# A change to a kernel

A Trainium2 kernel in raw Bass. Each change is traced through the code before it is run; then its result is given, and at the end why.

## The inputs

From the reference program:

~~~python
kernel_name = 'mk_lm_tower_d2_tok_ids2048_r4_48239a'
~~~

The reference program's inputs, by name, type and shape:

~~~text
x: int32 [8, 256]
L0_tok_Wq: float32 [4, 512, 128]
L0_tok_Wk: float32 [4, 512, 128]
L0_attn_Wr: float32 [2048, 512]
L0_attn_Wk: float32 [2048, 512]
L0_attn_Wv: float32 [2048, 512]
L0_attn_Wo: float32 [512, 2048]
L0_attn_time_decay: float32 [16, 128]
L0_attn_time_first: float32 [16, 128]
L0_attn_time_mix_k: float32 [1, 1, 512]
L0_attn_time_mix_v: float32 [1, 1, 512]
L0_attn_time_mix_r: float32 [1, 1, 512]
L0_ffn_w1: float32 [2048, 512]
L0_ffn_b1: float32 [2048]
L0_ffn_w2: float32 [512, 2048]
L0_ffn_b2: float32 [512]
L1_attn_Wq: float32 [512, 2048]
L1_attn_Wk: float32 [512, 2048]
L1_attn_Wv: float32 [512, 2048]
L1_attn_Wo: float32 [2048, 512]
L1_ffn_lut: float32 [16]
L1_ffn_gate_idx: int32 [1376, 512]
L1_ffn_up_idx: int32 [1376, 512]
L1_ffn_down_idx: int32 [512, 1376]
~~~

## The kernel

This version passes the check below. Parts that the changes do not touch are left out, as marked.

~~~python
from contextlib import ExitStack
import concourse.bass as bass
from concourse import mybir
ALU = mybir.AluOpType
ACT = mybir.ActivationFunctionType
AX = mybir.AxisListType
F32 = mybir.dt.float32
F16 = mybir.dt.float16
BF16 = mybir.dt.bfloat16
I32 = mybir.dt.int32
I16 = mybir.dt.int16
P = 128
B, S, D = 8, 256, 512
KT = D // P
NTOK = B * S
NT = NTOK // P
CH = 512
NC = NTOK // CH
TPC = CH // P
LAYERS = 4
HEADS = 16
FF = 2048
GLU = 1376
PW = 2048
# ... lines 25 to 29 left out
M_GROUPS = HEADS // 4
# ... lines 31 to 54 left out
def build(nc, a):
    with ExitStack() as ctx:
        def sb(name, shape, dt):
            return ctx.enter_context(nc.sbuf_tensor(name, shape, dt))
        def sem(name):
            return ctx.enter_context(nc.semaphore(name))
# ... lines 61 to 70 left out
        stat = sb("stat", [P, TPC, 6], F32)
# ... lines 72 to 80 left out
        ps = ctx.enter_context(nc.psum_tensor("ps", [P, 8, 512], F32))
# ... lines 82 to 89 left out
        tokT = [act_T(0), act_T(1)]
# ... lines 91 to 100 left out
        stg_full = [sem(f"stg_full{i}") for i in range(2)]
        consts_in, rest_in, b2_in = (sem(x) for x in (
            "consts_in", "rest_in", "b2_in"))
        w_ready, tw_hi, pet_in = (sem(x) for x in (
            "w_ready", "tw_hi", "pet_in"))
        setup_done, abs_done, wsum_ps, scale_done, b2_added = (sem(x) for x in (
            "setup_done", "abs_done", "wsum_ps", "scale_done", "b2_added"))
        dve_chain, act_chain, pool_chain, dec_chain = (sem(x) for x in (
            "dve_chain", "act_chain", "pool_chain", "dec_chain"))
        enc32, enc_hi, enc_lo, row32, row_hi, row_lo = (sem(x) for x in (
            "enc32", "enc_hi", "enc_lo", "row32", "row_hi", "row_lo"))
        ew_ps, ew_hi, ew_lo, p1_hi, p1_lo = (sem(x) for x in (
            "ew_ps", "ew_hi", "ew_lo", "p1_hi", "p1_lo"))
        pt_ps, pt_hi, pt_lo, pr_ps, pr_hi, pr_lo = (sem(x) for x in (
            "pt_ps", "pt_hi", "pt_lo", "pr_ps", "pr_hi", "pr_lo"))
        q_ps, k_ps, q_hi, k_hi, q_split, k_split = (sem(x) for x in (
            "q_ps", "k_ps", "q_hi", "k_hi", "q_split", "k_split"))
        scored, masked, row_max, exps, inv_sum, probs = (sem(x) for x in (
            "scored", "masked", "row_max", "exps", "inv_sum", "probs"))
        pT_ps, pT_hi, pT_split = (sem(x) for x in (
            "pT_ps", "pT_hi", "pT_split"))
        to_ps, to_free = (sem(x) for x in (
            "to_ps", "to_free"))
        ln_stat, ln_rstd, ln_x_ready, ln_T, ln_hi, ln_done = (sem(x) for x in (
            "ln_stat", "ln_rstd", "ln_x_ready", "ln_T", "ln_hi", "ln_done"))
        mix_tmp, mix_y, mix_hi, mix_lo = (sem(x) for x in (
            "mix_tmp", "mix_y", "mix_hi", "mix_lo"))
        r_ps, k2_ps, v_ps = (sem(x) for x in (
            "r_ps", "k2_ps", "v_ps"))
        r_sb, k_sb, kv_sb, scan_done, s_sb, o32_sb, o_hi, o_lo = (sem(x) for x in (
            "r_sb", "k_sb", "kv_sb", "scan_done", "s_sb", "o32_sb", "o_hi", "o_lo"))
        rw_hi, rw_lo, rw_out, rw_acc = (sem(x) for x in (
            "rw_hi", "rw_lo", "rw_out", "rw_acc"))
        rw_stored = [sem(f"rw_stored{i}") for i in range(2)]
        rw32_in = [sem(f"rw32_in{i}") for i in range(2)]
        rw_in = [sem(f"rw_in{i}") for i in range(4)]
        wo_ps, wo_acc = (sem(x) for x in (
            "wo_ps", "wo_acc"))
        idx_in, dec_out = (sem(x) for x in (
            "idx_in", "dec_out"))
        gidx_in, gdec_mask, gdec_leaf, gdec_done = (sem(x) for x in (
# ... lines 142 to 149 stand in the diff
            "ga_ps", "up_ps", "silu_sb", "prod_sb", "gl_hi", "gl_lo"))
        out_sem, tick = (sem(x) for x in (
            "out_sem", "tick"))
        te, ve, se, ge = nc.tensor, nc.vector, nc.scalar, nc.gpsimd
# ... lines 154 to 156 left out
        def weight_slot(stage, g):
            if stage == "ffn":
                return wa[:, g * 4096:g * 4096 + 4096]
            b_slot = planes[:, 2:4, :].rearrange("p a b -> p (a b)")
            return b_slot if g % 2 == 0 else wa[:, :]
        def halves(slot, piece, n=PW):
            at = piece * 2 * PW
            return [slot[:, at:at + n], slot[:, at + PW:at + PW + n]]
        def pe_project(u, bank, done, w, x, between=None):
            for kt in range(KT):
                if kt == 1 and between is not None:
                    between()
                for n, (i, j) in enumerate(PASSES):
                    mm = te.matmul(ps[:, bank, :], w(i, kt), x(j, kt), start=(kt == 0 and n == 0),
                                   stop=(kt == KT - 1 and n == 2))
            mm.then_inc(done, 1)
        def pe_scores(pe, u):
            pe.wait_ge(q_split, u + 1)
            pe.wait_ge(k_split, u + 1)
            for b in range(2):
# ... lines 177 to 181 left out
                for n, (i, j) in enumerate(PASSES):
                    mm = te.matmul(second, qs[i][:, t0 + P:t0 + S], ks[j][:, t0:t0 + S], start=(n == 0), stop=(n == 2))
            mm.then_inc(scored, 1)
        def pe_transpose_probs(pe, u):
            pe.wait_ge(probs, u + 1)
            for b in range(2):
                for i in range(3):
                    at = b * 384 + i * P
                    mm = te.transpose(ps[:, 4 + b, i * P:i * P + P], prob[:, at:at + P], ident[:, :])
            mm.then_inc(pT_ps, 1)
        def act_q(act, u):
            act.wait_ge(q_ps, u + 1)
            se.activation(qs[0], ps[:, 0, :], ACT.Copy, scale=SCALE).then_inc(q_hi, 1)
        def act_k(act, u):
            act.wait_ge(k_ps, u + 1)
            se.activation(ks[0], ps[:, 1, :], ACT.Copy).then_inc(k_hi, 1)
        def dve_q(dve, u):
            dve.wait_ge(q_hi, u + 1)
            ve.scalar_tensor_tensor(qs[1], ps[:, 0, :], SCALE, qs[0], ALU.mult, ALU.subtract).then_inc(q_split, 1)
        def dve_k(dve, u):
            dve.wait_ge(k_hi, u + 1)
            ve.tensor_tensor(ks[1], ps[:, 1, :], ks[0], ALU.subtract).then_inc(k_split, 1)
        def dve_max(dve, u):
            dve.wait_ge(scored, u + 1)
            mask = causal.rearrange("p (b k) -> p b k", b=1).to_broadcast([P, 2, P])
            for x in (ps[:, 2, 0:S].rearrange("p (b k) -> p b k", b=2), ps[:, 3, :].rearrange("p (b k) -> p b k", b=2)[:, :, P:S]):
                ins = ve.tensor_tensor(x, x, mask, ALU.add)
            ins.then_inc(masked, 1)
            dve.wait_ge(masked, u + 1)
            ve.tensor_reduce(nmax[:, 0:2], ps[:, 2, 0:S].rearrange("p (b k) -> p b k", b=2), AX.X, ALU.max, negate=True)
            ve.tensor_reduce(nmax[:, 2:4], ps[:, 3, :].rearrange("p (b k) -> p b k", b=2), AX.X, ALU.max, negate=True).then_inc(row_max, 1)
# ... lines 213 to 231 left out
        def act_pT(act, u):
            act.wait_ge(pT_ps, u + 1)
            se.activation(pT[0].rearrange("p (b k) -> p b k", b=2), pT_view, ACT.Copy).then_inc(pT_hi, 1)
        def dve_pT(dve, u):
            dve.wait_ge(pT_hi, u + 1)
            ve.tensor_tensor(pT[1].rearrange("p (b k) -> p b k", b=2), pT_view,
                             pT[0].rearrange("p (b k) -> p b k", b=2), ALU.subtract).then_inc(pT_split, 1)
# ... lines 239 to 245 left out
        TOK_W = wa[:, 8192:16384].rearrange("p (i l q k d) -> p i l q k d", i=2, l=LAYERS, q=2, k=KT)
# ... lines 247 to 264 left out
        def tok_project(pe, u):
# ... lines 266 to 277 left out
            for q, done in ((0, q_ps), (1, k_ps)):
                for b in range(2):
# ... lines 280 to 282 left out
                    for n, (i, j) in enumerate(PASSES):
                        mm = te.matmul(ps[:, q, b * S + P:b * S + S], ew_tile(l, i, c * TPC + 2 * b + 1)[:, q * P:q * P + P],
                                       p_cols(j, c, b)[:, S:384], start=False, stop=(n == 2))
                mm.then_inc(done, 1)
        def tok_ew(pe, u, b):
            l, c = TOK[u]
            k = nth(l, c, (0, 1, 2)) - 1
            if b == 0:
# ... lines 291 to 294 left out
                if u > LN_UNIT:
                    pe.wait_ge(ln_done, TPC)
# ... lines 297 to 300 left out
            for z in range(2):
                tt = c * TPC + 2 * b + z
                for kt in range(KT):
                    for n, (i, j) in enumerate(PASSES):
                        mm = te.matmul(ps[:, 6 + b, z * S:z * S + S].rearrange("p (q d) -> p q d", q=2),
                                       tokT[j][:, kt, tt * P:tt * P + P], TOK_W[:, i, l + 1, :, kt, :],
                                       start=(kt == 0 and n == 0), stop=(kt == KT - 1 and n == 2))
            mm.then_inc(ew_ps, 1)
        def tok_pt(pe, u):
# ... lines 310 to 315 left out
            for b in range(2):
# ... lines 317 to 321 left out
                for n, (x, y) in enumerate(PASSES):
                    mm = te.matmul(at[:, S:384], p_rows(x, c, b)[:, S:384], pT[y][:, t0 + S:t0 + 384], start=(n == 0), stop=(n == 2))
            mm.then_inc(pt_ps, 1)
        def tok_pr(pe, u):
            l, c = TOK[u]
            for b in range(2):
# ... lines 328 to 333 left out
                for n, (x, y) in enumerate(PASSES):
                    mm = te.matmul(at[:, 0:P], pT[y][:, t0:t0 + P], p_rows(x, c, b)[:, 0:P], start=(n == 0), stop=(n == 2))
            mm.then_inc(pr_ps, 1)
        TOK_OUT = [1, 3, 0, 2]
        def tok_out(pe, c):
            u = OUT_AT[c]
            if c == 0:
                pe.wait_ge(row_lo, NT)
            if c > 1:
                pe.wait_ge(ln_done, TPC)
# ... lines 344 to 346 left out
            for n, i in enumerate(TOK_OUT):
# ... lines 348 to 352 left out
                for z, (kk, at) in enumerate(terms):
                    for m, (x, y) in enumerate(PASSES):
                        mm = te.matmul(ps[:, 6 + n % 2, :], p_cols(y, c, b)[:, at:at + P], encR(x, kk),
                                       start=(z == 0 and m == 0), stop=(z == len(terms) - 1 and m == 2))
                mm.then_inc(to_ps, 1)
        def ln_x(e):
            if 4 <= e < 16:
                return middle(*((0, 2), (0, 3), (1, 0), (1, 1))[e % 4]).rearrange("p (k t) -> p k t", k=2)
            if e < 44:
                x = planes[:, (0 if e < 4 else 4) + e % 4 // 2, :].bitcast(F32).rearrange("p (k t) -> p k t", k=KT)
                at = (CH if e < 4 else 0) // 2
# ... lines 364 to 372 stand in the diff
        def ln_dve_chunk(dve, f, c, chain):
# ... lines 374 to 379 stand in the diff
            ve.tensor_scalar(rstd[:, c * TPC:c * TPC + TPC], mv[:, c * TPC:c * TPC + TPC, 1], EPS, None, ALU.add).then_inc(ln_stat, 1)
        def ln_pool_chunk(pool, f, c):
            pool.wait_ge(ln_stat, 4 * f + c + 1)
            r = rstd[:, c * TPC:c * TPC + TPC]
            ge.tensor_tensor(r, r, half[:, :], ALU.pow).then_inc(ln_rstd, 1)
        def ln_dve_x(dve, f, c, j):
            e = 16 * f + 4 * c + j
            tt = c * TPC + j
            if j == 0:
                dve.wait_ge(ln_rstd, 4 * f + c + 1)
            if e >= 4:
                dve.wait_ge(ln_T, e - 3)
            ve.tensor_scalar(ln_x(e), h[:, tt, :].rearrange("p (k t) -> p k t", k=2), mv[:, tt, 0:1], rstd[:, tt:tt + 1], ALU.subtract,
                             ALU.mult).then_inc(ln_x_ready, 1)
# ... lines 394 to 401 stand in the diff
        def ln_act(act, f, c, j):
            e = 16 * f + 4 * c + j
            tt = c * TPC + j
            act.wait_ge(ln_T, e + 1)
            src = ln_bank(e).rearrange("p (k t) -> p k t", k=KT)
            se.activation(tokT[0][:, :, tt * P:tt * P + P], src, ACT.Copy).then_inc(ln_hi, 1)
        def ln_dve_lo(dve, f, c, j):
            e = 16 * f + 4 * c + j
            tt = c * TPC + j
            dve.wait_ge(ln_hi, e + 1 - 16)
            src = ln_bank(e).rearrange("p (k t) -> p k t", k=KT)
            ve.tensor_tensor(tokT[1][:, :, tt * P:tt * P + P], src, tokT[0][:, :, tt * P:tt * P + P],
                             ALU.subtract).then_inc(ln_done, 1)
        def ln_chunk(eng, part, f, c):
            for j in range(TPC):
                part(eng, f, c, j)
        def last_pair(eng, p, pairs):
            return eng.If(p > pairs - 2)
        def first_pair(eng, p):
            return eng.If(p < 1)
        O_GL = 0
        def out_tile(pe, n, bank, pairs):
            pe.wait_ge(wo_acc, n + 1)
            for m, (x, y) in enumerate(pairs):
                mm = te.matmul(ps[:, bank, :], x, y, start=(m == 0), stop=(m == len(pairs) - 1))
            mm.then_inc(wo_ps, 1)
        def accumulate(dve, n, bank, tt):
            dve.wait_ge(wo_ps, n + 5)
            ve.tensor_tensor(h[:, tt, :], ps[:, bank, :], h[:, tt, :], ALU.add).then_inc(wo_acc, 1)
# ... lines 431 to 475 left out
        MO_PAIRS = M_GROUPS // 2
# ... lines 477 to 491 left out
        def rw_pe_proj(pe, c, n):
# ... lines 493 to 498 left out
            for what, done, free in ((0, r_ps, r_sb), (1, k2_ps, k_sb), (2, v_ps, kv_sb)):
                if t > 0:
                    pe.wait_ge(free, t)
                for kt in range(KT):
                    for z, (i, j) in enumerate(PASSES):
                        mm = te.matmul(ps[:, what, :], rw_w(q, what, i, kt, m), mix[what][j][:, kt, at:at + CH],
                                       start=(kt == 0 and z == 0), stop=(kt == KT - 1 and z == 2))
                mm.then_inc(done, 1)
        def rw_pe_out(pe, c, n):
# ... lines 508 to 511 left out
            for j in range(TPC):
                for z, (x, y) in enumerate(PASSES):
                    mm = te.matmul(ps[:, 4 + j, :], oT[t % 4][x][:, j * P:j * P + P], rw_wo(q, y, m),
                                   start=(n == 0 and z == 0), stop=(n == HEADS - 1 and z == 2))
            mm.then_inc(rw_out, 1)
# ... lines 517 to 526 left out
        def rw_act(act, c, n):
# ... lines 528 to 531 left out
            se.activation(r_buf, ps[:, 0, :], ACT.Sigmoid).then_inc(r_sb, 1)
# ... lines 533 to 535 left out
            se.activation(k_buf, ps[:, 1, :], ACT.Copy).then_inc(k_sb, 1)
# ... lines 537 to 539 left out
            se.activation(oT[t % 4][0], o_buf, ACT.Copy).then_inc(o_hi, 1)
# ... lines 541 to 571 left out
        def rw_dve_lo(dve, t):
            dve.wait_ge(o_hi, t + 1)
            ve.tensor_tensor(oT[t % 4][1], o_buf, oT[t % 4][0], ALU.subtract).then_inc(o_lo, 1)
        def rw_dve_acc(dve, c):
            dve.wait_ge(rw_out, HEADS * (c + 1))
            for j in range(TPC):
# ... lines 578 to 585 stand in the diff
            i = 0
            for c in range(NC):
                for n in range(HEADS):
# ... lines 589 to 591 left out
                    if c < NC - 1:
                        if n == 2:
                            ln_dve_chunk(dve, 0, c + 1, chain)
                        if n == 3:
                            ln_chunk(dve, ln_dve_x, 0, c + 1)
                        if 8 <= n < 8 + KT:
                            mix_dve(dve, c + 1, n - 8)
                    if (c, n) in LN_FF:
                        f1 = LN_FF.index((c, n))
                        dve.wait_ge(rw_acc, TPC * (f1 + 1))
                        ln_dve_chunk(dve, 1, f1, chain)
                    if c == NC - 1:
                        if n >= 4:
                            ln_dve_lo(dve, 1, (n - 4) // TPC, (n - 4) % TPC)
# ... lines 606 to 683 left out
        def gdec_pool_split(pool, b):
# ... lines 685 to 690 left out
            ge.tensor_tensor(lo, x, hi, ALU.subtract).then_inc(gfree, 1)
        def split(pool, k, before, dst, nth, n=PW):
# ... lines 693 to 697 left out
            for x in range(0, n, CH):
                ins = ge.tensor_tensor(dst[1][:, x:x + CH], stg[:, k, x:x + CH], dst[0][:, x:x + CH], ALU.subtract)
            ins.then_inc(w_ready, 1)
        f32_buf = [w32(i * 512, 512) for i in range(2)]
        NF = NC * HEADS
        FF_LAG, FF_BUF = 4, 6
        gT = [[w16(1024 + (n * 2 + i) * 256, 512) for i in range(2)] for n in range(FF_BUF)]
        magic = 1.5 * 2.0 ** 23
        def ff_pe_proj(pe, t):
            c, k = t // HEADS, t % HEADS
            g, m = k // 4, k % 4
            slot = weight_slot("ffn", g)
            if c == 0 and m == 0:
                pe.wait_ge(w_ready, WR_FF + 2 * g + 1)
            if k == 0:
                pe.wait_ge(ln_done, 16 + 4 * (c + 1))
            if t < 3:
                pe.wait_ge((r_sb, k_sb, kv_sb)[t], NC * HEADS)
            else:
                pe.wait_ge(g32, t - 2)
            for kt in range(KT):
                at = kt * CH + m * P
                for x in range(2):
                    mm = te.matmul(ps[:, t % 3, :], slot[:, at:at + P], tokT[x][:, kt, c * CH:c * CH + CH],
                                   start=(kt == 0 and x == 0), stop=(kt == KT - 1 and x == 1))
            mm.then_inc(h_ps, 1)
        def ff_pe_out(pe, t):
            c, k = t // HEADS, t % HEADS
            g, m = k // 4, k % 4
            slot = weight_slot("ffn", g)
            if c == 0 and m == 0:
# ... lines 729 to 741 stand in the diff
            if t == 0:
                act.wait_ge(o_lo, NC * HEADS)
            elif t > 1:
                act.wait_ge(g_lo, t - 1)
            se.activation(f32_buf[t % 2], ps[:, t % 3, :], ACT.Gelu, bias=par[:, C_B1 + t % HEADS:C_B1 + t % HEADS + 1]).then_inc(g32, 1)
            act.wait_ge(g32, t + 1)
            if t >= FF_BUF:
                act.wait_ge(ff_out, t - FF_BUF + 1)
            se.activation(gT[t % FF_BUF][0], f32_buf[t % 2], ACT.Copy).then_inc(g_hi, 1)
        def ff_dve(dve, t):
# ... lines 752 to 760 stand in the diff
            if tt == 0:
                dve.wait_ge(b2_in, 16)
            x = h[:, tt, :].rearrange("p (k t) -> p k t", k=2)
            ve.tensor_tensor(x, x, b2row, ALU.add).then_inc(b2_added, 1)
        def ff_ln(t):
            c, k = t // HEADS, t % HEADS
# ... lines 767 to 769 left out
        def ff_pe(pe):
            for t in range(NF):
                ff_pe_proj(pe, t)
                if t < 2:
                    rw_pe_out(pe, NC - 1, HEADS - 2 + t)
                if t >= FF_LAG:
                    ff_pe_out(pe, t - FF_LAG)
                if ff_ln(t):
                    ln_pe(pe, *ff_ln(t))
            ff_pe_out(pe, NF - FF_LAG)
            pe.wait_ge(g32, NF)
# ... lines 781 to 787 stand in the diff
                ff_act(act, t)
                if ff_ln(t):
                    ln_act(act, *ff_ln(t))
        def ff_dve_all(dve, chain):
            i = DEC_BLOCKS - len(FF_DEC)
            for t in range(NF):
                c, k = t // HEADS, t % HEADS
# ... lines 795 to 797 left out
                if c > 0 and k == FF_LAG - 1:
                    ff_dve_acc(dve, c - 1)
                if k == 4:
# ... lines 801 to 803 left out
                    else:
                        dve.wait_ge(ff_acc, TPC * c)
                    ln_dve_chunk(dve, f, x, chain)
# ... lines 807 to 832 left out
        MU = LAYERS * NC
        vT = [[planes[:, 4, (q * 2 + i) * 2048:(q * 2 + i) * 2048 + 2048].rearrange("p (t d) -> p t d", t=TPC) for i in range(2)] for q in range(2)]
        oH = [[[planes[:, 5, ((q * 4 + j) * 2 + i) * 512:((q * 4 + j) * 2 + i) * 512 + 512] for i in range(2)] for j in range(4)] for q in range(2)]
        VB, OB, FB = 7, 6, 7
        def mo_u(p, s, j):
            return p * 32 + MU + 4 * s + j
        def mo_q(pe, p, s, j, which, between=None):
            g, c = s // 4, s % 4
            slot = weight_slot("moba", g)
            u = mo_u(p, s, j)
# ... lines 843 to 860 stand in the diff
            pe.wait_ge(mo_lo, p * 32 + 4 * s)
            pe.wait_ge(mw_acc, p * 32 + 4 * s + tt + 4)
            q = (s - 1) % 2
            pairs = [(oH[q][j][x][:, tt * P:tt * P + P], halves(prev_slot, 3)[y][:, j * D:j * D + D]) for j in range(4) for x, y in PASSES]
            for z, (x, y) in enumerate(pairs):
                mm = te.matmul(ps[:, FB, :], x, y, start=(z == 0), stop=(z == len(pairs) - 1))
            mm.then_inc(mw_ps, 1)
        TAIL_BANK = [FB, 0, 1, 2]
        def mo_out_tail(pe, tt, slot):
            n = MO_PAIRS * 32
            if tt == 0:
                pe.wait_ge(mo_lo, n)
                pe.wait_ge(mw_acc, n + 4)
            pairs = [(oH[1][j][x][:, tt * P:tt * P + P], halves(slot, 3)[y][:, j * D:j * D + D]) for j in range(4) for x, y in PASSES]
            for z, (x, y) in enumerate(pairs):
                mm = te.matmul(ps[:, TAIL_BANK[tt], :], x, y, start=(z == 0), stop=(z == len(pairs) - 1))
            mm.then_inc(mw_ps, 1)
        def mo_pv(pe, p, s, j):
            u = mo_u(p, s, j)
            pe.wait_ge(pT_split, u + 1)
            for b in range(2):
                for z, (x, y) in enumerate(PASSES):
                    te.matmul(ps[:, OB, b * S:b * S + S], vT[s % 2][x][:, 2 * b, j * P:j * P + P], pT[y][:, b * 384:b * 384 + S],
                              start=(z == 0), stop=False)
                for z, (x, y) in enumerate(PASSES):
                    mm = te.matmul(ps[:, OB, b * S + P:b * S + S], vT[s % 2][x][:, 2 * b + 1, j * P:j * P + P],
                                   pT[y][:, b * 384 + S:b * 384 + 384], start=False, stop=(z == 2))
            mm.then_inc(mo_ps, 1)
        def mo_rounds(eng, body):
            with eng.Fori(0, MO_PAIRS) as p:
                for s in range(8):
                    nstep = (p, s + 1) if s < 7 else (p + 1, 0)
                    cond = None if s < 7 else p < MO_PAIRS - 1
                    for j in range(4):
                        nround = (p, s, j + 1) if j < 3 else (*nstep, 0)
# ... lines 896 to 913 stand in the diff
                    pe.wait_ge(mv_lo, p * 32 + 4 * (s + 1) + j + 1)
                else:
# ... lines 916 to 927 stand in the diff
                act_q(act, mo_u(*nround))
            with Maybe(act, scond):
                mo_act_v(act, *nstep, j)
            act_pT(act, u)
            with Maybe(act, rcond):
                act_k(act, mo_u(*nround))
# ... lines 934 to 951 stand in the diff
                mo_dve_v(dve, *nstep, j)
            dve_pT(dve, u)
            with Maybe(dve, rcond):
                dve_k(dve, mo_u(*nround))
            n = p * 32 + 4 * s + j
            dve.wait_ge(mo_hi, n + 1)
# ... lines 958 to 966 stand in the diff
        sg_buf = [w32(i * 512, 512) for i in range(2)]
        hT = [[[w16(1024 + ((q * 4 + m) * 2 + i) * 256, 512) for i in range(2)] for m in range(4)] for q in range(2)]
        def glu_halves(g, piece):
            if g < 2:
                return halves(weight_slot("glu", g), piece)
            if piece == 2:
                return [stg[:, 0, i * 1024:i * 1024 + 1024].bitcast(F16) for i in range(2)]
            slot = weight_slot("glu", 1 - piece)
            return [slot[:, 6 * PW + i * PW:7 * PW + i * PW] for i in range(2)]
        def gl_rows(g, m):
            return G_LAST if g == 2 and m == 2 else P
        def gl_pe_proj(pe, t):
# ... lines 979 to 981 left out
            elif c == 0:
                pe.wait_ge(gfree, GDEC_BLOCKS)
            for m in range(G_TILES[g]):
                n = gl_base(t) + m
                if n >= 2:
                    pe.wait_ge(prod_sb, n - 1)
                W = G_TILES[g] * P
                for piece, done in ((0, ga_ps), (1, up_ps)):
                    bank = 2 * (n % 2) + piece
                    for kt in range(KT):
                        for z, (i, j) in enumerate(PASSES):
                            at = kt * W + m * P
                            mm = te.matmul(ps[:, bank, :], glu_halves(g, piece)[i][:, at:at + P],
# ... lines 995 to 1000 stand in the diff
            for j in range(TPC):
                pairs = []
                for m in range(G_TILES[g]):
                    r = gl_rows(g, m)
                    pairs += [(hT[t % 2][m][x][0:r, j * P:j * P + P], glu_halves(g, 2)[y][0:r, m * D:m * D + D]) for x, y in PASSES]
                out_tile(pe, O_GL + 4 * t + j, 6 + j % 2, pairs)
        def gl_act(act, t):
            g, c = GL_T[t]
            for m in range(G_TILES[g]):
# ... lines 1010 to 1013 left out
                se.activation(sg_buf[n % 2], ps[:, 2 * (n % 2), :], ACT.Silu).then_inc(silu_sb, 1)
                act.wait_ge(prod_sb, n + 1)
# ... lines 1016 to 1021 stand in the diff
                n = gl_base(t) + m
                dve.wait_ge(silu_sb, n + 1)
                dve.wait_ge(up_ps, n + 1)
# ... lines 1025 to 1030 stand in the diff
            act.wait_ge(ln_T, e + 1)
            if c < 2 and j == 0:
                act.wait_ge(setup_done, c + 1)
# ... lines 1034 to 1037 left out
            se.activation(x_buf(c)[:, :, b, at:at + P], src, ACT.Copy).then_inc(ln_done, 1)
# ... lines 1039 to 1041 left out
        def mix_dve(dve, c, kt):
            def lo(x):
                dve.wait_ge(mix_hi, x + 1)
                ve.tensor_tensor(mix_dst(x, 1), mix_out(x), mix_dst(x, 0), ALU.subtract).then_inc(mix_lo, 1)
            q, x = 4 * c + kt, x_buf(c)
            if kt == 0:
                dve.wait_ge(ln_done, 4 * c + 4)
            if q >= 2:
                dve.wait_ge(mix_y, 3 * (q - 1))
            ve.tensor_tensor(mix_t(c, q % 2), x[:, kt, :, 1:257], x[:, kt, :, 0:256], ALU.subtract).then_inc(mix_tmp, 1)
# ... lines 1052 to 1062 left out
        def mix_act(act, c, kt):
            for e in range(12 * c + 3 * kt, 12 * c + 3 * kt + 3):
                act.wait_ge(mix_y, e + 1)
                se.activation(mix_dst(e, 0), mix_out(e), ACT.Copy).then_inc(mix_hi, 1)
        def rw_split_act(act, j):
            act.wait_ge(rw_stored[j % 2], 16 * (j // 2 + 1))
            for x in range(2):
                act.wait_ge(rw32_in[x], 16 * (j + 1))
                at = j % 2 * 2 * PW + x * RW_HALF
                se.activation(wa[:, at:at + RW_HALF], stg[:, 0, x * RW_HALF:x * RW_HALF + RW_HALF], ACT.Copy).then_inc(rw_hi, 1)
        def rw_split_pool(pool, j):
            at = j % 2 * 2 * PW
            for z in range(2):
                pool.wait_ge(rw_hi, 2 * j + z + 1)
                for x in range(z * RW_HALF, z * RW_HALF + RW_HALF, CH):
                    ins = ge.tensor_tensor(wa[:, at + PW + x:at + PW + x + CH], stg[:, 0, x:x + CH], wa[:, at + x:at + x + CH], ALU.subtract)
# ... lines 1079 to 1084 left out
        def tok_pe(pe):
            pe.wait_ge(w_ready, 1)
            for kt in range(KT):
                pe.wait_ge(enc_lo, kt + 1)
                for q, done in ((0, q_ps), (1, k_ps)):
                    for n, (i, j) in enumerate(PASSES):
                        mm = te.matmul(ps[:, q, :], TOK_W[:, i, 0, q, kt, :], tokT[j][:, kt, 0:CH], start=(kt == 0 and n == 0),
                                       stop=(kt == KT - 1 and n == 2))
                    if kt == KT - 1:
                        mm.then_inc(done, 1)
# ... lines 1095 to 1124 left out
        def tok_act_out(act, c):
            for n, i in enumerate(TOK_OUT):
                act.wait_ge(to_ps, TPC * c + n + 1)
                se.activation(h[:, c * TPC + i, :], ps[:, 6 + n % 2, :], ACT.Copy).then_inc(to_free, 1)
# ... lines 1129 to 1310 left out
        def _(sp):
# ... lines 1312 to 1349 left out
            def load_rw(q):
                if q < 2:
                    if q == 0:
                        sp.wait_ge(ew_ps, 2 * (MU - NC))
# ... lines 1354 to 1360 left out
                elif q == 3:
                    sp.wait_ge(to_ps, NT)
# ... lines 1363 to 1409 left out
            sp.wait_ge(rw_out, HEADS * NC)
# ... lines 1411 to 1432 left out
            for i in range(6):
                n = (G_WIDTH if i % 3 < 2 else D_WIDTH)[i // 3]
                if i == 5:
                    sp.wait_ge(mo_ps, MO_PAIRS * 32)
                    sp.wait_ge(mw_ps, 8 + MO_PAIRS * 32)
                    sp.dma_start(gdec_idx, a["glu_idx"][:, GDEC_AT:G_COLS]).then_inc(gidx_in, 16)
# ... lines 1439 to 1448 stand in the diff
                pool.wait_ge(tw_hi, i + 1)
                for x in range(0, 1024, CH):
                    ins = ge.tensor_tensor(tok_w_dst(i, 1)[:, x:x + CH], stg[:, i % 2, x:x + CH], tok_w_dst(i, 0)[:, x:x + CH], ALU.subtract)
                ins.then_inc(w_ready, 1)
            for u in range(MU):
                for r in ROWS_AT.get(u, ()):
                    pool.wait_ge(row_hi, r + 1)
                    ge.tensor_tensor(encR(1, r), tok_tmp[r % 4], encR(0, r), ALU.subtract).then_inc(row_lo, 1)
# ... lines 1457 to 1459 left out
            def ffn_piece(g, k):
                dst = weight_slot("ffn", g)[:, k * PW:k * PW + PW]
                ternary(pool, k, P_FF[k] + g, k, dst, 2 * g + k)
            def slot_free(slot):
                last = max(q for q in range(RW_UNITS) if RW_SLOT[q] == slot)
# ... lines 1465 to 1483 left out
            pool.wait_ge(rw_out, HEADS * NC)
# ... lines 1485 to 1489 left out
            pool.wait_ge(ff_out, NF)
# ... lines 1491 to 1494 left out
            def gl_w(g):
                for k in range(3):
                    i = 3 * g + k
                    n = (G_WIDTH if k < 2 else D_WIDTH)[g]
                    split(pool, i % 2, P_GL[i % 2] + i // 2, halves(weight_slot("glu", g), k, n), PC_MO + 16 + i, n)
# ... lines 1500 to 1507 left out
        def _(act):
            tok_act(act)
            se.activation(wtmp[:, :], par[:, C_DECAY:C_DECAY + HEADS], ACT.Exp).then_inc(act_chain, 1)
            act.wait_ge(act_chain, 1)
            se.activation(wdec[:, :], wtmp[:, :], ACT.Exp, scale=-1.0).then_inc(act_chain, 1)
            rw_act_all(act)
            ff_act_all(act)
# ... lines 1515 to 1531 stand in the diff
            def chain(ins):
                k[0] += 1
                ins.then_inc(dve_chain, 1)
                dve.wait_ge(dve_chain, k[0])
            ve.memset(ones, 1.0)
            ve.memset(wsum[:, :], 0.0).then_inc(wo_ps, 4)
            ve.memset(half[:, :], -0.5).then_inc(wo_acc, 2)
# ... lines 1539 to 1541 left out
            ve.memset(stat[:, :, :], 0.0).then_inc(dec_chain, 1)
            ve.memset(mv[:, :, :], 0.0).then_inc(mw_ps, 8)
            ve.memset(rstd[:, :], 0.0).then_inc(mw_acc, 8)
            def setup():
# ... lines 1546 to 1549 left out
                chain(ve.tensor_copy(tok_rows, tok_rows_i))
            dve.wait_ge(consts_in, 48)
            tok_dve(dve, chain, setup)
            dve.wait_ge(wsum_ps, 1)
            chain(ve.tensor_reduce(wsc[:, 0:2], ps[:, 7, 0:8].rearrange("p (w g) -> p w g", w=2), AX.X, ALU.add))
            chain(ve.tensor_scalar(wsc[:, 2:4], wsc[:, 0:2], 1.0 / (FF * D), 1e-8, ALU.mult, ALU.max))
            ve.reciprocal(wsc[:, 4:6], wsc[:, 2:4]).then_inc(scale_done, 1)
            dve.wait_ge(to_free, NT)
# ... lines 1558 to 1563 left out
            dve.wait_ge(act_chain, 2)
            rw_dve_all(dve, chain)
            rw_dve_lo(dve, HEADS * NC - 1)
# ... lines 1567 to 1596 stand in the diff
                    if at in (0, 2, 4):
                        gdec_dve_mask(dve, b)
                    if at in (0, 2, 5):
                        gdec_dve_leaves(dve, b)
                    if at in (1, 3, 6):
# ... lines 1602 to 1611 stand in the diff
                    gdec_step(t, 4 + j)
            for j in range(TPC):
                accumulate(dve, O_GL + 44 + j, 6 + j % 2, 12 + j)
        @block.tensor
        def _(pe):
            tok_pe(pe)
            pe.wait_ge(abs_done, 2 * F_GROUPS)
            pe.wait_ge(to_free, NT)
            te.matmul(ps[:, 7, 0:8], ones, wsum[:, :], start=True, stop=True).then_inc(wsum_ps, 1)
# ... lines 1621 to 1646 stand in the diff
    import concourse.bacc as bacc
    from concourse.bass_utils import run_bass_kernel_spmd
    x = np.asarray(inputs["x"])
# ... lines 1650 to 1692 left out
        np.eye(P, dtype=f), np.where(i[None, :] > i[:, None], f(-1e30), f(0)),
# ... lines 1694 to 1708 left out
~~~

## The check

Each version is built for the chip and then run in the instruction-level simulator with its race detector on. The run must end, and the outputs must be finite and agree with the reference within bounds. A version can fail by a data race, a semaphore race, a deadlock, NaN or inf, wrong values, a read of memory that it has not written, or a refusal by the build. The simulator fills memory that was never written with NaN and refuses most reads of bytes that still belong to an earlier tile.

## Change 1, to the kernel above

~~~diff
--- before.py
+++ after.py
@@ -142,8 +142,8 @@
             "gidx_in", "gdec_mask", "gdec_leaf", "gdec_done"))
         gsplit, gfree = (sem(x) for x in (
             "gsplit", "gfree"))
-        h_ps, g32, g_hi, g_lo, ff_out, ff_acc = (sem(x) for x in (
-            "h_ps", "g32", "g_hi", "g_lo", "ff_out", "ff_acc"))
+        h_ps, g32, g_hi, g_lo, ff_out, ff_bank, ff_acc = (sem(x) for x in (
+            "h_ps", "g32", "g_hi", "g_lo", "ff_out", "ff_bank", "ff_acc"))
         mv_ps, mv_hi, mv_lo, mo_ps, mo_hi, mo_lo, mw_ps, mw_acc = (sem(x) for x in (
             "mv_ps", "mv_hi", "mv_lo", "mo_ps", "mo_hi", "mo_lo", "mw_ps", "mw_acc"))
         ga_ps, up_ps, silu_sb, prod_sb, gl_hi, gl_lo = (sem(x) for x in (
@@ -364,9 +364,13 @@
                 return x[:, 2 * (e % 2):2 * (e % 2) + 2, at:at + CH // 2]
             return w32(5382 + e % 4 * 512, 512).rearrange("p (k t) -> p k t", k=2)
         def ln_bank(e):
-            if 4 <= e < 48:
-                return ps[:, 3 if e < 44 else 6, :]
-            return ps[:, (6 if e < 4 else 4) + e % 2, :]
+            if e < 4:
+                return ps[:, 6 + e % 2, :]
+            if e < 44:
+                return ps[:, 3, :]
+            if e < 48:
+                return ps[:, (7, 4, 5, 6)[e - 44], :]
+            return ps[:, 4 if e < 56 else 4 + e % 2, :]
         def middle(plane, kt):
             at = kt * NTOK + CH
             return planes[:, plane, at:at + 2 * CH].bitcast(F32)
@@ -374,6 +378,8 @@
             for j in range(TPC):
                 ins = ve.bn_stats(stat[:, j, :], h[:, c * TPC + j, :])
             chain(ins)
+            ln_dve_rstd(dve, f, c, chain)
+        def ln_dve_rstd(dve, f, c, chain):
             for j in range(TPC):
                 ins = ve.bn_aggr(mv[:, c * TPC + j, :], stat[:, j, :])
             chain(ins)
@@ -394,8 +400,10 @@
         def ln_pe(pe, f, c, j):
             e = 16 * f + 4 * c + j
             pe.wait_ge(ln_x_ready, e + 1)
-            if e >= 2:
-                pe.wait_ge(ln_done, e if 4 <= e < 48 else e - 1)
+            if 4 <= e <= 44 or 48 <= e < 57:
+                pe.wait_ge(ln_done, e)
+            elif 2 <= e < 4 or e >= 57:
+                pe.wait_ge(ln_done, e - 1)
             for kt in range(KT):
                 mm = te.transpose(ln_bank(e)[:, kt * P:kt * P + P], ln_x(e)[:, kt // 2, kt % 2 * P:kt % 2 * P + P], ident[:, :])
             mm.then_inc(ln_T, 1)
@@ -578,8 +586,8 @@
                 x = h[:, c * TPC + j, :]
                 ve.tensor_tensor(x, ps[:, 4 + j, :], x, ALU.add).then_inc(rw_acc, 1)
         RW_DEC = [(0, 1, 3, 4, 5, 6, 7, 12, 13, 14, 15), (0, 1, 3, 4, 5, 6, 7, 12, 13, 14, 15),
-                  (0, 1, 3, 4, 5, 6, 7, 12, 13, 14, 15), (0, 3, 6, 9, 12, 15)]
-        FF_DEC = (3, 11, 17, 20, 25, 28, 33, 36, 41)
+                  (0, 1, 3, 4, 5, 6, 7, 12, 13, 14, 15), (0, 3, 6, 8, 11, 13)]
+        FF_DEC = (3, 15, 17, 21, 31, 34, 38, 47, 50)
         LN_FF = [(NC - 2, 14), (NC - 1, 3), (NC - 1, 7)]
         assert sum(map(len, RW_DEC)) + len(FF_DEC) == DEC_BLOCKS
         def rw_dve_all(dve, chain):
@@ -729,13 +737,15 @@
                 pe.wait_ge(w_ready, WR_FF + 2 * g + 2)
             if t == 0:
                 pe.wait_ge(rw_acc, TPC * NC)
-            elif k == 0:
-                pe.wait_ge(ff_acc, TPC * c)
             pe.wait_ge(g_lo, t + 1)
             for j in range(TPC):
+                if c > 0 and k == 0:
+                    pe.wait_ge(ff_acc, TPC * (c - 1) + j + 1)
                 for x in range(2):
                     mm = te.matmul(ps[:, 4 + j, :], gT[t % FF_BUF][x][:, j * P:j * P + P], slot[:, PW + m * D:PW + m * D + D],
                                    start=(k == 0 and x == 0), stop=(k == HEADS - 1 and x == 1))
+                if k == HEADS - 1 and j < TPC - 1:
+                    mm.then_inc(ff_bank, 1)
             mm.then_inc(ff_out, 1)
         def ff_act(act, t):
             act.wait_ge(h_ps, t + 1)
@@ -752,9 +762,12 @@
             dve.wait_ge(g_hi, t + 1)
             ve.tensor_tensor(gT[t % FF_BUF][1], f32_buf[t % 2], gT[t % FF_BUF][0], ALU.subtract).then_inc(g_lo, 1)
         def ff_dve_acc(dve, c):
-            dve.wait_ge(ff_out, HEADS * (c + 1))
             dve.wait_ge(b2_added, TPC * (c + 1))
             for j in range(TPC):
+                if j < TPC - 1:
+                    dve.wait_ge(ff_bank, (TPC - 1) * c + j + 1)
+                else:
+                    dve.wait_ge(ff_out, HEADS * (c + 1))
                 x = h[:, c * TPC + j, :]
                 ve.tensor_tensor(x, ps[:, 4 + j, :], x, ALU.add).then_inc(ff_acc, 1)
         def ff_dve_b2(dve, tt):
@@ -781,7 +794,10 @@
             pe.wait_ge(w_ready, WR_MO + 4)
             mo_q(pe, 0, 0, 0, 0)
             mo_q(pe, 0, 0, 0, 1)
-            for t in range(NF - FF_LAG + 1, NF):
+            ff_pe_out(pe, NF - FF_LAG + 1)
+            pe.wait_ge(ln_done, 44)
+            mo_v(pe, 0, 0, 0, V_FIRST[0])
+            for t in range(NF - FF_LAG + 2, NF):
                 ff_pe_out(pe, t)
         def ff_act_all(act):
             for t in range(NF):
@@ -843,18 +859,19 @@
             pe_project(u, which, k_ps if which else q_ps,
                        lambda i, kt: halves(slot, which)[i][:, kt * CH + j * P:kt * CH + j * P + P],
                        lambda i, kt: tokT[i][:, kt, c * CH:c * CH + CH], between)
-        def mo_v(pe, p, s, j):
+        V_FIRST = [3, 4, 5, 6]
+        def mo_v(pe, p, s, j, bank=VB):
             g, c = s // 4, s % 4
             slot = weight_slot("moba", g)
             if c == 0 and j == 0 and not (isinstance(p, int) and s == 0):
                 pe.wait_ge(w_ready, p * 8 + WR_MO + 4 * g + 4)
-            pe.wait_ge(mv_lo, p * 32 + 4 * s + j)
             if not (isinstance(p, int) and s == 0):
+                pe.wait_ge(mv_lo, p * 32 + 4 * s + j)
                 pe.wait_ge(mw_acc, p * 32 + 4 * s + j)
             tt = c * TPC + j
             for kt in range(KT):
                 for z, (x, y) in enumerate(PASSES):
-                    mm = te.matmul(ps[:, VB, :], tokT[x][:, kt, tt * P:tt * P + P], halves(slot, 2)[y][:, kt * CH:kt * CH + CH],
+                    mm = te.matmul(ps[:, bank, :], tokT[x][:, kt, tt * P:tt * P + P], halves(slot, 2)[y][:, kt * CH:kt * CH + CH],
                                    start=(kt == 0 and z == 0), stop=(kt == KT - 1 and z == 2))
             mm.then_inc(mv_ps, 1)
         def mo_out(pe, p, s, tt, prev_slot):
@@ -896,18 +913,23 @@
                         body(p, s, j, nround, nstep, cond if j == 3 else None, cond)
         def mo_pe(pe, p, s, j, nround, nstep, rcond, scond):
             u = mo_u(p, s, j)
+            def transposes():
+                if s > 6 or (s == 6 and j > 0):
+                    with last_pair(pe, p, MO_PAIRS):
+                        pe.wait_ge(ln_done, 24 + 4 * s + j)
+                pe_transpose_probs(pe, u)
             with Maybe(pe, rcond):
                 mo_q(pe, *nround, 0)
+            if s == 0 and j == 0:
+                pe.wait_ge(ln_done, 48)
             with Maybe(pe, scond):
                 mo_v(pe, *nstep, j)
             if rcond is None:
-                mo_q(pe, *nround, 1, lambda: pe_transpose_probs(pe, u))
+                mo_q(pe, *nround, 1, transposes)
             else:
-                pe_transpose_probs(pe, u)
+                transposes()
                 with Maybe(pe, rcond):
                     mo_q(pe, *nround, 1)
-            if s == 0 and j == 0:
-                pe.wait_ge(ln_done, 48)
             mo_pv(pe, p, s, j)
             with Maybe(pe, (p > 0) if s == 0 else None):
                 if s < 7:
@@ -916,12 +938,15 @@
                     with Maybe(pe, scond):
                         pe.wait_ge(mv_lo, p * 32 + 4 * (s + 1) + j + 1)
                 mo_out(pe, p, s, j, weight_slot("moba", ((s - 1) % 8) // 4))
+            if s >= 6:
+                with last_pair(pe, p, MO_PAIRS):
+                    ln_pe(pe, 3, s - 6, j)
             with Maybe(pe, rcond):
                 pe_scores(pe, mo_u(*nround))
-        def mo_act_v(act, p, s, j):
+        def mo_act_v(act, p, s, j, bank=VB):
             n = p * 32 + 4 * s + j
             act.wait_ge(mv_ps, n + 1)
-            se.activation(vT[s % 2][0][:, j, :], ps[:, VB, :], ACT.Copy).then_inc(mv_hi, 1)
+            se.activation(vT[s % 2][0][:, j, :], ps[:, bank, :], ACT.Copy).then_inc(mv_hi, 1)
         def mo_act(act, p, s, j, nround, nstep, rcond, scond):
             u = mo_u(p, s, j)
             with Maybe(act, rcond):
@@ -934,18 +959,24 @@
             n = p * 32 + 4 * s + j
             act.wait_ge(mo_ps, n + 1)
             se.activation(oH[s % 2][j][0], ps[:, OB, :], ACT.Copy).then_inc(mo_hi, 1)
+            if s >= 6:
+                with last_pair(act, p, MO_PAIRS):
+                    ln_act(act, 3, s - 6, j)
             with Maybe(act, rcond):
                 act_exp(act, mo_u(*nround))
-        def mo_dve_v(dve, p, s, j):
+        def mo_dve_v(dve, p, s, j, bank=VB):
             n = p * 32 + 4 * s + j
             dve.wait_ge(mv_hi, n + 1)
-            ve.tensor_tensor(vT[s % 2][1][:, j, :], ps[:, VB, :], vT[s % 2][0][:, j, :], ALU.subtract).then_inc(mv_lo, 1)
+            ve.tensor_tensor(vT[s % 2][1][:, j, :], ps[:, bank, :], vT[s % 2][0][:, j, :], ALU.subtract).then_inc(mv_lo, 1)
         def mo_dve_acc(dve, p, s, tt, bank=FB):
             dve.wait_ge(mw_ps, p * 32 + 4 * s + tt + 5)
             x = h[:, ((s - 1) % 4) * TPC + tt, :]
             ve.tensor_tensor(x, ps[:, bank, :], x, ALU.add).then_inc(mw_acc, 1)
-        def mo_dve(dve, p, s, j, nround, nstep, rcond, scond):
+        def mo_dve(dve, p, s, j, nround, nstep, rcond, scond, chain):
             u = mo_u(p, s, j)
+            if s >= 6:
+                with last_pair(dve, p, MO_PAIRS):
+                    ln_dve_x(dve, 3, s - 6, j)
             with Maybe(dve, rcond):
                 dve_q(dve, mo_u(*nround))
             with Maybe(dve, scond):
@@ -958,9 +989,18 @@
             ve.tensor_tensor(oH[s % 2][j][1], ps[:, OB, :], oH[s % 2][j][0], ALU.subtract).then_inc(mo_lo, 1)
             with Maybe(dve, (p > 0) if s == 0 else None):
                 mo_dve_acc(dve, p, s, j)
+            if s >= 6:
+                with last_pair(dve, p, MO_PAIRS):
+                    ln_dve_lo(dve, 3, s - 6, j)
             with Maybe(dve, rcond):
                 dve_max(dve, mo_u(*nround))
                 dve_norm(dve, mo_u(*nround))
+            if s >= 5:
+                with last_pair(dve, p, MO_PAIRS):
+                    dve.wait_ge(mw_acc, 8 + 49 + 4 * (s - 5) + j)
+                    chain(ve.bn_stats(stat[:, j, :], h[:, (s - 5) * TPC + j, :]))
+                    if j == TPC - 1:
+                        ln_dve_rstd(dve, 3, s - 5, chain)
         GL_T = [(g, c) for g in range(3) for c in range(NC)]
         def gl_base(t):
             return sum(G_TILES[g] for g, _ in GL_T[:t])
@@ -995,6 +1035,8 @@
                                            tokT[j][:, kt, c * CH:c * CH + CH], start=(kt == 0 and z == 0),
                                            stop=(kt == KT - 1 and z == 2))
                     mm.then_inc(done, 1)
+                if t == 1:
+                    ln_pe(pe, 3, 3, m)
         def gl_pe_out(pe, t):
             g, c = GL_T[t]
             pe.wait_ge(gl_lo, gl_base(t + 1))
@@ -1016,6 +1058,8 @@
                 if m == 0 and t >= 2:
                     act.wait_ge(wo_ps, O_GL + 4 * t)
                 se.activation(hT[t % 2][m][0], sg_buf[n % 2], ACT.Copy).then_inc(gl_hi, 1)
+                if t == 1:
+                    ln_act(act, 3, 3, m)
         def gl_dve(dve, t, between):
             g, c = GL_T[t]
             for m in range(G_TILES[g]):
@@ -1025,6 +1069,8 @@
                 ve.tensor_tensor(sg_buf[n % 2], sg_buf[n % 2], ps[:, 2 * (n % 2) + 1, :], ALU.mult).then_inc(prod_sb, 1)
                 dve.wait_ge(gl_hi, n + 1)
                 ve.tensor_tensor(hT[t % 2][m][1], sg_buf[n % 2], hT[t % 2][m][0], ALU.subtract).then_inc(gl_lo, 1)
+                if t == 1:
+                    ln_dve_lo(dve, 3, 3, m)
                 between(t, m)
         def mix_act_copy(act, f, c, j):
             e = 16 * f + 4 * c + j
@@ -1439,10 +1485,13 @@
                 sp.wait_ge(w_ready, WR_GL + i - 1)
                 sp.dma_start(stg[:, i % 2, 0:n], dec_dram[:, at:at + n]).then_inc(stg_full[i % 2], 16)
                 at += n
-            for c in range(NC):
+            for c in range(NC - 1):
                 sp.wait_ge(wo_acc, 2 + O_GL + 4 * (2 * NC + c) + 4)
                 sp.dma_start(a["out"][:, c * TPC:c * TPC + TPC, :], h[:, c * TPC:c * TPC + TPC, :]).then_inc(out_sem, 16)
-            sp.wait_ge(out_sem, 16 * NC)
+            for tt in range(NT - TPC, NT):
+                sp.wait_ge(wo_acc, 2 + O_GL + 4 * 2 * NC + tt + 1)
+                sp.dma_start(a["out"][:, tt:tt + 1, :], h[:, tt:tt + 1, :]).then_inc(out_sem, 16)
+            sp.wait_ge(out_sem, 16 * (NC - 1 + TPC))
         @block.gpsimd
         def _(pool):
             for i in range(LAYERS):
@@ -1515,17 +1564,14 @@
             act.wait_ge(g_lo, NF)
             act_q(act, MU)
             act_k(act, MU)
-            mo_act_v(act, 0, 0, 0)
+            for j in range(TPC):
+                mo_act_v(act, 0, 0, j, V_FIRST[j])
+            ln_chunk(act, ln_act, 2, NC - 1)
             act_exp(act, MU)
-            for j in range(1, TPC):
-                mo_act_v(act, 0, 0, j)
-            ln_chunk(act, ln_act, 2, NC - 1)
             mo_rounds(act, lambda *x: mo_act(act, *x))
-            ln_chunk(act, ln_act, 3, 0)
+            ln_chunk(act, ln_act, 3, 2)
             for t in range(len(GL_T)):
                 gl_act(act, t)
-                if t < NC - 1:
-                    ln_chunk(act, ln_act, 3, t + 1)
         @block.vector
         def _(dve):
             k = [0]
@@ -1567,30 +1613,29 @@
             ff_dve_all(dve, chain)
             dve_q(dve, MU)
             dve_k(dve, MU)
+            mo_dve_v(dve, 0, 0, 0, V_FIRST[0])
             ff_dve_acc(dve, NC - 1)
-            mo_dve_v(dve, 0, 0, 0)
-            dve_max(dve, MU)
             dve.wait_ge(ff_acc, TPC * NC)
             ln_dve_chunk(dve, 2, NC - 1, chain)
+            mo_dve_v(dve, 0, 0, 1, V_FIRST[1])
+            mo_dve_v(dve, 0, 0, 2, V_FIRST[2])
+            ln_chunk(dve, ln_dve_x, 2, NC - 1)
+            mo_dve_v(dve, 0, 0, 3, V_FIRST[3])
+            dve_max(dve, MU)
+            ln_chunk(dve, ln_dve_lo, 2, NC - 1)
             dve_norm(dve, MU)
-            for j in range(1, TPC):
-                mo_dve_v(dve, 0, 0, j)
-            ln_chunk(dve, ln_dve_x, 2, NC - 1)
-            ln_chunk(dve, ln_dve_lo, 2, NC - 1)
-            def mo_dve_round(p, s, j, *rest):
-                mo_dve(dve, p, s, j, *rest)
-                if s >= 5 and j == 3:
-                    with last_pair(dve, p, MO_PAIRS):
-                        dve.wait_ge(mw_acc, 8 + 52 + 4 * (s - 5))
-                        ln_dve_chunk(dve, 3, s - 5, chain)
-            mo_rounds(dve, mo_dve_round)
-            ln_chunk(dve, ln_dve_x, 3, 0)
-            for tt in range(TPC):
-                mo_dve_acc(dve, MO_PAIRS, 0, tt, TAIL_BANK[tt])
-            ln_chunk(dve, ln_dve_lo, 3, 0)
+            mo_rounds(dve, lambda *x: mo_dve(dve, *x, chain))
+            ln_chunk(dve, ln_dve_x, 3, 2)
+            ln_dve_lo(dve, 3, 2, 0), ln_dve_lo(dve, 3, 2, 1)
+            mo_dve_acc(dve, MO_PAIRS, 0, 0, TAIL_BANK[0])
+            ln_dve_lo(dve, 3, 2, 2)
+            mo_dve_acc(dve, MO_PAIRS, 0, 1, TAIL_BANK[1])
+            ln_dve_lo(dve, 3, 2, 3)
+            mo_dve_acc(dve, MO_PAIRS, 0, 2, TAIL_BANK[2])
+            mo_dve_acc(dve, MO_PAIRS, 0, 3, TAIL_BANK[3])
             dve.wait_ge(mw_acc, 8 + 64)
             ln_dve_chunk(dve, 3, 3, chain)
-            ln_chunk(dve, ln_dve_x, 3, 1)
+            ln_chunk(dve, ln_dve_x, 3, 3)
             def gdec_step(t, at):
                 b = 3 * t - 2 + (at // 2 if at < 4 else 2) if t > 0 else 0
                 if b < GDEC_BLOCKS and (t > 0 or at >= 4):
@@ -1602,10 +1647,6 @@
                         gdec_dve_pick(dve, b)
             for t in range(len(GL_T)):
                 gl_dve(dve, t, gdec_step)
-                if t < NC - 1:
-                    ln_chunk(dve, ln_dve_lo, 3, t + 1)
-                if t < NC - 2:
-                    ln_chunk(dve, ln_dve_x, 3, t + 2)
                 for j in range(TPC):
                     if t > 0:
                         accumulate(dve, O_GL + 4 * (t - 1) + j, 6 + j % 2, GL_T[t - 1][1] * TPC + j)
@@ -1621,26 +1662,31 @@
             pe.wait_ge(scale_done, 1)
             rw_pe(pe)
             ff_pe(pe)
-            pe.wait_ge(ff_acc, TPC * NC)
-            mo_v(pe, 0, 0, 0)
+            pe.wait_ge(mv_lo, 1)
             pe_scores(pe, MU)
             for j in range(1, TPC):
-                mo_v(pe, 0, 0, j)
-            ln_chunk(pe, ln_pe, 2, NC - 1)
+                pe.wait_ge(ff_acc, TPC * (NC - 1) + j)
+                mo_v(pe, 0, 0, j, V_FIRST[j])
+            for j in range(TPC):
+                if j == 0:
+                    pe.wait_ge(ff_acc, TPC * NC)
+                else:
+                    pe.wait_ge(mv_lo, j + 1)
+                ln_pe(pe, 2, NC - 1, j)
             mo_rounds(pe, lambda *x: mo_pe(pe, *x))
-            for tt in range(TPC):
-                mo_out_tail(pe, tt, weight_slot("moba", 1))
-            ln_chunk(pe, ln_pe, 3, 0)
-            pe.wait_ge(ln_done, 52)
+            ln_pe(pe, 3, 2, 0), ln_pe(pe, 3, 2, 1)
+            mo_out_tail(pe, 0, weight_slot("moba", 1))
+            ln_pe(pe, 3, 2, 2)
+            mo_out_tail(pe, 1, weight_slot("moba", 1))
+            ln_pe(pe, 3, 2, 3)
+            mo_out_tail(pe, 2, weight_slot("moba", 1))
+            mo_out_tail(pe, 3, weight_slot("moba", 1))
             gl_pe_proj(pe, 0)
-            ln_chunk(pe, ln_pe, 3, 1)
             for t in range(len(GL_T)):
                 if t < len(GL_T) - 1:
-                    if t + 1 < NC:
+                    if t in (1, 2):
                         pe.wait_ge(ln_done, 48 + 4 * (t + 2))
                     gl_pe_proj(pe, t + 1)
-                if t + 2 < NC:
-                    ln_chunk(pe, ln_pe, 3, t + 2)
                 gl_pe_out(pe, t)
 def kernel(**inputs):
     import numpy as np
~~~

### Trace

**Step 1. Hunks in order.**
- Semaphore `ff_bank` is added.
- `ln_bank`: e<4 gives 6+e%2; e 4..43 gives 3; e 44..47 gives 7,4,5,6; e 48..55 gives 4; e≥56 gives 4+e%2.
- `ln_dve_rstd` is split out. `ln_pe` waits change: e 45..47 lose theirs.
- `RW_DEC`/`FF_DEC` positions move.
- `ff_pe_out`/`ff_dve_acc` go per bank (`ff_bank`, `ff_acc`, banks 4..7).
- `ff_pe` adds an early `mo_v` in bank 3. `mo_v`, `mo_act_v` and `mo_dve_v` take a bank, with `V_FIRST=[3,4,5,6]`.
- `mo_pe`: `transposes()` gets a `ln_done` wait, the wait for 48 moves up, and `ln_pe(3, s-6, j)` enters in the last pair. `mo_act` and `mo_dve` match it.
- GL: LN chunk 3 is interleaved at t==1.
- SP: the last output chunk is stored tile by tile.
- ACT, DVE and PE tops are reordered. On PE, `pe.wait_ge(ln_done, 52)` disappears after the tail.

**Step 2. FFN bank handoff.** At c=0, k=15, j=0..2 post `ff_bank` 1,2,3 and j=3 posts `ff_out` 16. DVE waits `(TPC - 1) * c + j + 1` = 1,2,3, then 16. At c=3 it waits 10,11,12, then 64. PE at c=1, k=0 waits `ff_acc` 1..4 before banks 4..7, and each count means that the bank was read. Every bank reuse has its own count.

**Step 3. Decode positions.** The last `RW_DEC` row still has 6 entries and `FF_DEC` 9, so the assert sum is unchanged. The bodies that gate each decode are partly left out; nothing printed shows a cycle.

**Step 4. First V tiles.** Is bank 3 free for `mo_v(0,0,0,0,3)`? `pe.wait_ge(ln_done, 44)` covers e=43, the last LN user of bank 3. `pe_scores(MU)` reuses bank 3 after `pe.wait_ge(mv_lo, 1)`. V j=1,2,3 in banks 4,5,6 wait `ff_acc` 13,14,15, which are exactly the accumulations of those banks. e=44 in bank 7 waits `ff_acc` 16. e=45,46,47 in banks 4,5,6 wait `mv_lo` 2,3,4. Each matches.

DVE order is V0, acc, V1, V2, four `ln_dve_x`, V3, `dve_max`, four lo parts. For e=47, `ln_T` ≥ 44 is met by e=43. ACT does four V copies, four LN copies, then exp. PE e=47 needs V3, which ACT copied without needing LN. No cycle.

**Step 5. Round (0,0,0).** `mo_q` writes bank 0 before the moved `ln_done` 48. Bank 7 (`mo_v`), banks 4,5 (probability transposes) and bank 6 (`mo_pv`) all come after 48, so all four LN readers are finished.

**Step 6. LN in the last pair.** At (1,6,0), `ln_pe` e=48 writes bank 4. `mo_pv` before it waited `pT_split` u+1, so both readers of bank 4 are done. At (1,6,1) `transposes()` waits 24+24+1=49, which is the lo part of e=48. At (1,7,0) it waits 52, and at (1,7,3) 55. After the loop e=56 waits 56.

`tokT` chunk 0 is rewritten at s=6, while PE projects chunks 2 and 3; chunk 1 is rewritten at s=7, after s=5 ended.

The statistics wait is 8+49 at s=5, j=0. Accumulations by then are 28 (pair 0) + 20 + 1 = 49, plus the seed 8. At s=7, j=3 it is 8+60, again matching. Reads of `h` follow the right writes. DVE's lo part waits `ln_hi`, ACT waits `ln_T`, and PE reaches `ln_pe` after `mo_out`, whose inputs DVE has already supplied. No cycle.

**Step 7. LN chunk 2 after the rounds.** e=56 (bank 4) waits 56; e=57 (bank 5) waits 56. e=58 waits 57, freeing bank 4; e=59 waits `ln_done` 58, freeing bank 5. DVE supplies 57 and 58 before its first tail accumulation, so PE can continue.

**Step 8. Tail banks against the first GLU projection.** `TAIL_BANK = [FB, 0, 1, 2]`, so tail matmuls write banks 7,0,1,2. Readers are `mo_dve_acc(... TAIL_BANK[tt])`. `gl_pe_proj(pe, 0)` uses `bank = 2 * (n % 2) + piece`: n=0 writes banks 0 and 1; n=1 writes 2 and 3. Only `if n >= 2` waits `prod_sb`.

What orders the bank 0 matmul with `start` after DVE's read of tail 1? In the old code DVE did four tail accumulations and only then `ln_chunk(dve, ln_dve_lo, 3, 0)`, while PE stood at `ln_done` 52 before `gl_pe_proj(pe, 0)`. That wait also released banks 0,1,2.

New DVE order: lo e=56, lo 57 (`ln_done` 58), acc 0 (bank 7), lo 58 (59), acc 1 (bank 0), lo 59 (60), acc 2 (bank 1), acc 3 (bank 2). The new PE order is e=56, e=57, tail 0, e=58, tail 1, e=59, tail 2, tail 3, `gl_pe_proj(0)`. The largest `ln_done` value PE has waited for is 58, which comes before even acc 0. `mo_out_tail` waits `mw_acc` only at tt==0, for n+4=68, the end of the loop's accumulations. Thus acc 1, 2 and 3 are covered by no printed PE wait.

**Step 9. Can the unprinted lines close it?** Lines 979 to 981 are left out. The visible `elif c == 0: pe.wait_ge(gfree, GDEC_BLOCKS)` suggests that the other branch waits for weights. A GLU g=0 weight count comes from Pool's `split`, and its slot is the planes half, while the tail uses `weight_slot("moba", 1)`; no DVE tail accumulation need precede it. The removed `ln_done` wait was the printed release. The content of those three lines remains unseen.

For n=1, bank 2 holds tail 3, accumulated last on DVE, just after the final tail matmul. PE reaches it after only n=0's 24 matmuls, with no printed wait. The Trainium skill's PSUM page says a TensorE write and a VectorE read of one bank × quadrant must be semaphore-guarded, so being usually late enough is no order.

**Step 10. GLU part.** With four tiles in g=0, `ln_pe(3,3,m)` at t==1 gives e=60..63 in banks 4,5,4,5. e=62 waits 61, supplied by DVE's lo at t=1, m=0. PE's projection m=2 waits `prod_sb`, already behind. PE waits 60 before proj(2) and 64 before proj(3), and both are reachable. Bank 7 in `gl_pe_out(0)` follows `gl_lo`, after acc 0. The SP store waits 2+32+tt+1; tt=12 gives 47, equal to 2+44+1.

**Step 11. Weighing.** FFN, first V and in-loop LN handoffs close on exact counts. The tail does not: banks 0, 1 and 2 are read by `mo_dve_acc` and overwritten by `gl_pe_proj(pe, 0)` with the release removed. Values would probably survive by timing, but the race detector should report the unordered pair first. The doubt lies in the three unseen lines.

Verdict before the run: it fails with a data race (chance of passing: 24 in 100).

### Result

The version failed with a data race.

~~~text
PsumBankConflict: PSUM bank conflict (core 0): PE WRITE(ps) and the earlier DVE READ(ps) both use PSUM bank 0, partitions 0-31, and nothing orders them: the earlier instruction is DVE instruction #2721 and engine PE is only synchronized with DVE instructions through #2718.
Prior Instruction I-8336 : DVE TensorTensor wait:S[mw_ps]>=70 out=[dt.float32@h_set+6656:[[8192, 128], [1, 512]]] in=[dt.float32@ps_set:[[4096, 128], [1, 512]], dt.float32@h_set+6656:[[8192, 128], [1, 512]]] op=AluOpType.add  update:S[mw_acc]++1
Current Instruction I-19120 :  PE Matmult wait:S[w_ready]>=31 out=[dt.float32@ps_set:[[4096, 128], [1, 512]]] in=[dt.float16@planes_set:[[49152, 128], [1, 512]], dt.float16@planes_set+16384:[[49152, 128], [1, 128]]] start_tensor_calc=True stop_tensor_calc=False tile_size=(128, 128) tile_position=(0, 0) 
~~~

## Trying a fix

Step 8 found this. DVE's read waits `mw_ps` 70, making it tail accumulation 1 in bank 0, #2721; PE, synchronized through #2718, starts `gl_pe_proj(pe, 0)`. Banks 1 and 2 share the hole. One wait for `mw_acc` 8 + 64 releases all three.

~~~diff
--- before.py
+++ after.py
@@ -1682,4 +1682,5 @@
             mo_out_tail(pe, 2, weight_slot("moba", 1))
             mo_out_tail(pe, 3, weight_slot("moba", 1))
+            pe.wait_ge(mw_acc, 8 + MO_PAIRS * 32)
             gl_pe_proj(pe, 0)
             for t in range(len(GL_T)):
~~~

The loop leaves `mw_acc` at 68 and the four tail accumulations raise it to 72, so every tail bank is read before PE reuses it. DVE needs only tail matmuls and LN work that PE has already issued, so no cycle forms, and no later increment exceeds 72. The remaining risk is a second fault in the GLU part, where LN chunk 3 is interleaved and some lines are unprinted; its printed counts match. Chance of passing: 86 in 100.

The patched version passed the check.

The run confirms that this one wait closes the reported bank 0 conflict and that nothing behind it fails the check; it does not test banks 1 and 2 separately, and the patched version was not run on a chip. The patch cures the fault. It orders slightly more than the fault needs: n=0 writes only banks 0 and 1 and needs `mw_acc` 71, so 72 also holds it for the last tail accumulation, which only n=1 needs.

## Why change 1 failed

The rule is the skill's PSUM page: semaphore-guard PSUM by bank × quadrant. Before the change, `pe.wait_ge(ln_done, 52)` did so indirectly, because DVE ran every tail accumulation ahead of the LN parts that posted that count. After the change count 52 is posted inside the loop, before any tail accumulation, so keeping that wait would not have released these banks.

On a chip nothing orders them either: an overlap raises `PSUM_COLLISION` and corrupts reads, and an early overwrite loses the tail result. How often it would occur was not run.

The trace in hindsight. Step 8 decided it, by setting the new DVE order against the removed wait.

Step 9 left the unprinted lines open. The message, with a `w_ready` wait on the matmul and no order to the DVE read, settles that they release nothing for bank 0. For banks 1 and 2, which the message does not name, the same gap follows from step 8's order but was not reported by a run. The patched version puts all three behind one count. Step 3 partly rested on left-out gates; the patched version keeps those positions and passes in the simulator.

To carry over. When the work of an engine that posts a count is reordered, or a wait on that count is deleted, list every PSUM bank that the wait released indirectly. Check that the next matmul into each bank is still behind a wait, its own or an earlier one on PE, for a count posted by that bank's last read or by a later compute instruction of the same engine.
